# A change to a kernel

A Trainium2 kernel in raw Bass. Each change is traced through the code before it is run; then its result is given, and at the end why.

## The inputs

From the reference program:

~~~python
kernel_name = 'mk_xattn_ffn_d1_seqx_r4_77f853'
~~~

The reference program's inputs, by name, type and shape:

~~~text
x: float32 [8, 256, 256]
ctx_1024: float32 [8, 256, 256]
mask_BxS2_ik1: int32 [8, 256]
L0_ffn_w1_w: float32 [1024, 256]
L0_ffn_w1_s: float32 [1024]
L0_ffn_w2_w: float32 [1024, 256]
L0_ffn_w2_s: float32 [1024]
L0_ffn_h1_w: float32 [1024, 1024]
L0_ffn_h1_s: float32 [1024]
L0_ffn_h2_w: float32 [1024, 1024]
L0_ffn_h2_s: float32 [1024]
L0_ffn_w3_w: float32 [256, 1024]
L0_ffn_w3_s: float32 [256]
~~~

## The kernel

This version passes the check below. Parts that the changes do not touch are left out, as marked.

~~~python
from contextlib import ExitStack
import concourse.bass as bass
from concourse import mybir
F32 = mybir.dt.float32
F32R = mybir.dt.float32r
BF16 = mybir.dt.bfloat16
I32 = mybir.dt.int32
U16 = mybir.dt.uint16
ALU = mybir.AluOpType
ACT = mybir.ActivationFunctionType
AXIS = mybir.AxisListType
P = 128
BATCH, SEQ, EMB, HID = 8, 256, 256, 1024
PAIR = 2
TOK = PAIR * SEQ
TILES = BATCH // PAIR
ROWS = TOK // P
EC = EMB // P
HC = HID // P
KEYS = P + SEQ
EPS = 1e-5
SCALE = float(EMB) ** -0.5
MASKED = -5.0e35
FLOOR = -1.0e35
PIECE = 1024
GU_P = 2 * EC * HID // PIECE
H_P = HC * HID // PIECE
DOWN_P = HC * EMB // PIECE
PIECES = GU_P + 2 * H_P + DOWN_P
HID1_CHUNKS = ((0, 3), (3, 5), (5, 8))
HID2_CHUNKS = ((0, 3), (3, 5), (5, 8))
GATE_UP_A, GATE_UP_B, GATE_UP_C, HID1A, HID1B, HID1C, HID2A, HID2B, LAST = range(9)
FLAG_ENDS = (1, 2, 4, 7, 9, 12, 15, 17, PIECES)
FLAG_PIECES = tuple(zip((0, *FLAG_ENDS), FLAG_ENDS))
RING = 6
CH = 3 * HC
FIRST_ROWS = (1, 0, 3, 2)
def xattn_ffn(nc, x, ctx_rows_d, ctx_cols_d, mask_d, weights_d, scales_d, down_scale_d, out):
    staged_d = nc.dram_tensor("weights_staged", [PIECES, P, PIECE], F32).ap()
    x_v = x.rearrange("(t r p) d -> t p r d", p=P, r=ROWS)
    ctx_v = ctx_rows_d.rearrange("(t r p) d -> t p r d", p=P, r=ROWS)
    out_v = out.rearrange("(t r p) d -> t p r d", p=P, r=ROWS)
    stack = ExitStack()
    with stack:
        def sb(name, shape, dt=F32):
            return stack.enter_context(nc.sbuf_tensor(name, shape, dt))
        def sem(name):
            return stack.enter_context(nc.semaphore(name))
# ... lines 49 to 53 left out
        x_in = sb("x_in", [P, ROWS, EMB])
        x_attn = sb("x_attn", [P, ROWS, EMB])
        residual = sb("residual", [P, ROWS, EMB])
        ctx_rows = sb("ctx_rows", [P, ROWS, EMB])
        ctx_cols = sb("ctx_cols", [P, EC, TOK])
        mask = sb("mask", [P, PAIR, KEYS])
        work = sb("work", [P, ROWS * EMB])
        turned = sb("turned", [P, EC * TOK])
# ... lines 62 to 65 left out
        ident = sb("ident", [P, P])
        tri = sb("tri", [P, PAIR, P])
# ... lines 68 to 73 left out
        mean_var = sb("mean_var", [P, ROWS, 2])
        var_eps = sb("var_eps", [P, ROWS])
        rstd = sb("rstd", [P, ROWS])
        minus_half = sb("minus_half", [P, ROWS])
        row_max = sb("row_max", [P, ROWS])
        neg_max = sb("neg_max", [P, ROWS])
        row_sum = sb("row_sum", [P, ROWS])
# ... lines 81 to 83 left out
        xn = work[:].rearrange("p (r d) -> p r d", r=ROWS)
        probs = work[:, 0:PAIR * KEYS].rearrange("p (b k) -> p b k", b=PAIR)
        q_cols = turned[:].rearrange("p (b c t) -> p b c t", b=PAIR, c=EC)
        test_out = scaled[:].rearrange("p n d -> p (n d)").bitcast(BF16)
        xn_first = act32[:, 0:2].rearrange("p n (r d) -> p (n r) d", d=EMB)
        first_pieces = [h_hi[1][:, 2 * n:2 * n + 2].rearrange("p c t -> p (c t)") for n in range(2)]
        raw_pieces = [gate[:].rearrange("p n t -> p (n t)"), residual[:].rearrange("p r d -> p (r d)")]
        probs_t = turned[:, 0:PAIR * KEYS].rearrange("p (b k) -> p b k", b=PAIR)
        gate_scale, up_scale, h1_scale, h2_scale = (scales[:, n] for n in range(4))
        att = [stack.enter_context(nc.psum_tensor(f"att{n}", [P, 512], F32)) for n in range(2)]
        ring = [stack.enter_context(nc.psum_tensor(f"ring{n}", [P, 512], F32)) for n in range(RING)]
        first_bank = [ring[0], ring[1], att[0], att[1]]
        staged = [sem(f"staged{n}") for n in range(PIECES)]
        loaded = [sem(f"loaded{n}") for n in range(PIECES)]
        scales_in = sem("scales_in")
        down_scale_in = sem("down_scale_in")
        x_loaded = [sem(f"x_loaded{b}") for b in range(PAIR)]
        ctx_cols_in = sem("ctx_cols_in")
        ctx_rows_in = sem("ctx_rows_in")
        mask_loaded = sem("mask_loaded")
        out_stored = sem("out_stored")
        ident_made = sem("ident_made")
        idle_made = sem("idle_made")
        tri_made = sem("tri_made")
        pool_step = sem("pool_step")
        rstd_ready = sem("rstd_ready")
        ones_made = sem("ones_made")
# ... lines 111 to 121 left out
        moments = sem("moments")
        xn_ready = sem("xn_ready")
        maxed = sem("maxed")
        mask_step = sem("mask_step")
        mask_made = sem("mask_made")
        neg_ready = sem("neg_ready")
        inv_ready = sem("inv_ready")
# ... lines 129 to 141 left out
        gate_mm = sem("gate_mm")
        raw_in = [sem(f"raw_in{n}") for n in range(2)]
        first_copied = sem("first_copied")
        first_stats = sem("first_stats")
        first_moments = sem("first_moments")
        first_rstd = sem("first_rstd")
        first_dev = [sem(f"first_dev{r}") for r in range(ROWS)]
        first_turned = sem("first_turned")
        first_q = [sem(f"first_q{r}") for r in range(ROWS)]
        first_scores = [sem(f"first_scores{r}") for r in range(ROWS)]
        first_maxed = sem("first_maxed")
# ... lines 153 to 171 left out
        def probs_cols(r):
            return slice(0, P) if r % 2 == 0 else slice(P, KEYS)
        def key_cols(q):
            return slice(0, P) if q == 0 else slice(P, KEYS)
        block = stack.enter_context(nc.Block())
        @block.sync
        def _(sp):
            def load_queries(t):
                for b in range(PAIR):
                    rows = slice(2 * b, 2 * b + 2)
                    sp.dma_start(x_in[:, rows], x_v[t][:, rows]).then_inc(x_loaded[b], 16)
            def load_keys(t):
                sp.dma_start(ctx_cols[:], ctx_cols_d[t]).then_inc(ctx_cols_in, 16)
            def load_mask(t):
                sp.dma_start(mask[:, :, P:KEYS].bitcast(I32), mask_d[t].partition_broadcast(P)).then_inc(mask_loaded, 16)
            def load_values(t):
                sp.dma_start(ctx_rows[:], ctx_v[t]).then_inc(ctx_rows_in, 16)
            def load_next(t):
                sp.wait_ge(x_attn_done, ROWS * t)
                load_queries(t)
                load_keys(t)
                load_mask(t)
                load_values(t)
            def stage(n):
                sp.dma_start(staged_d[n], weights_d[n]).then_inc(staged[n], 16)
# ... lines 197 to 203 left out
            def load_raw(n):
                sp.dma_start(raw_pieces[n], weights_d[n]).then_inc(raw_in[n], 16)
            load_queries(0)
            load_mask(0)
            load_keys(0)
            load_raw(0)
            load_values(0)
            load_raw(1)
            stage(2)
# ... lines 213 to 239 left out
        def _(pool):
            steps = [0]
            def chain(ins):
                ins.then_inc(pool_step, 1)
                steps[0] += 1
                pool.wait_ge(pool_step, steps[0])
            chain(nc.gpsimd.memset(ident[:], 0.0))
            nc.gpsimd.affine_select(out=ident[:], in_=ident[:], compare_op=ALU.not_equal, fill=1.0, base=0,
                                    pattern=[[-1, P]], channel_multiplier=1).then_inc(ident_made, 1)
            chain(nc.gpsimd.memset(minus_half[:], -0.5))
            chain(nc.gpsimd.memset(tri[:], 0.0))
            chain(nc.gpsimd.affine_select(out=tri[:], in_=tri[:], compare_op=ALU.is_ge, fill=MASKED, base=0,
                                          pattern=[[0, PAIR], [-1, P]], channel_multiplier=1))
            nc.gpsimd.memset(ones[:], 1.0).then_inc(ones_made, 1)
            def make_mask(t):
                pool.wait_ge(mask_loaded, 16 * (t + 1))
                chain(nc.gpsimd.tensor_scalar(mask[:, :, P:KEYS], mask[:, :, P:KEYS].bitcast(I32), 0.0, MASKED,
                                              ALU.is_equal, ALU.mult))
                nc.gpsimd.tensor_tensor(mask[:, :, 2 * P:KEYS], mask[:, :, 2 * P:KEYS], tri[:], op=ALU.add
                                        ).then_inc(mask_made, 1)
                nc.gpsimd.tensor_tensor(mask[:, :, 0:P], mask[:, :, P:2 * P], tri[:], op=ALU.add
                                        ).then_inc(mask_made, 1)
            def rstd_of(cols):
                chain(nc.gpsimd.tensor_scalar(var_eps[:, cols], mean_var[:, cols, 1], 1.0, EPS, ALU.mult, ALU.add))
                return nc.gpsimd.tensor_tensor(rstd[:, cols], var_eps[:, cols], minus_half[:, cols], op=ALU.pow)
            def make_rstd(t, norm):
                pool.wait_ge(moments, ROWS * (2 * (t - 1) + norm + 1))
                rstd_of(slice(0, ROWS)).then_inc(rstd_ready, 1)
            def first_rstd_of(rows, count):
                pool.wait_ge(first_moments, count)
                rstd_of(slice(min(rows), max(rows) + 1)).then_inc(first_rstd, len(rows))
            def first_weights(n):
                pool.wait_ge(raw_in[n], 16)
                nc.gpsimd.tensor_copy(first_pieces[n], raw_pieces[n]).then_inc(first_copied, 1)
            make_mask(0)
            first_rstd_of((0, 1), 2)
            first_rstd_of((2, 3), 4)
            first_weights(0)
            first_rstd_of((1,), 5)
            first_rstd_of((0,), 6)
            first_weights(1)
            first_rstd_of((2, 3), 8)
# ... lines 282 to 286 left out
        def _(act):
            def test_piece(n, piece=None, landed=None):
                act.wait_ge(landed or loaded[n], 16)
                if n:
                    act.wait_ge(low_summed, n)
                low = (weights[:, n] if piece is None else piece).bitcast(U16)[:, 0:2 * PIECE:2]
                nc.scalar.activation(test_out, low, ACT.Copy, accum_out=low_sums[:, n:n + 1]
                                     ).then_inc(low_summed, 1)
# ... lines 295 to 299 left out
            def first_deviation(r, count):
                act.wait_ge(first_moments, count)
                nc.scalar.activation(xn[:, r], x_in[:, r], ACT.Identity, bias=mean_var[:, r, 0:1], scale=-1.0
                                     ).then_inc(first_dev[r], 1)
            def first_queries(r):
                act.wait_ge(first_turned, FIRST_ROWS.index(r) + 1)
                b, q = divmod(r, 2)
                nc.scalar.activation(q_cols[:, b, :, q * P:(q + 1) * P],
                                     first_bank[r][:, 0:EMB].rearrange("p (c t) -> p c t", c=EC), ACT.Copy,
                                     scale=-SCALE).then_inc(first_q[r], 1)
            def first_exponentials(r):
                act.wait_ge(first_neg[r], 1)
                cols = probs[:, r // 2, probs_cols(r)]
                nc.scalar.activation(cols, cols, ACT.Exp, bias=neg_max[:, r:r + 1], scale=rstd[:, r:r + 1],
                                     accum_out=row_sum[:, r:r + 1]).then_inc(first_probs[r], 1)
            def first_evacuate_probs(r):
                act.wait_ge(first_probs_turned[r], 1)
                cols = probs_cols(r)
                nc.scalar.activation(probs_t[:, r // 2, cols], first_bank[r][:, cols], ACT.Copy
                                     ).then_inc(first_probs_t[r], 1)
            def first_split(r):
                act.wait_ge(first_xn_turned[r], 1)
                nc.scalar.activation(xn_hi[:, :, r * P:(r + 1) * P],
                                     first_bank[r][:, 0:EMB].rearrange("p (c t) -> p c t", c=EC), ACT.Copy
                                     ).then_inc(first_xn_hi[r], 1)
# ... lines 325 to 366 left out
            def tile(t, tests=None, more=True):
                tests = tests or {}
                first_layer(t, tests.get("first layer", []))
                for layer in range(2):
                    for c in range(HC):
                        gelu(t, layer, c)
                        if (layer, c) == (0, 1):
                            set_residual(t)
                        for n in tests.get((layer, c), []):
                            test_piece(n)
                        if more and (layer, c) == (0, HID1_CHUNKS[1][1] - 1):
                            evacuate_q(t + 1)
                        if more and (layer, c) == (0, HC - 1):
                            exponentials(t + 1)
                if more:
                    split_xn(t + 1)
                    load_table(1, ACT.Silu)
            def load_table(n, function):
                nc.scalar.activation(table_out[:, n:n + 1], zero_col[:], function)
            act.wait_ge(down_free, ROWS)
            load_table(0, ACT.Exp)
            first_deviation(1, 1)
            first_queries(1)
            first_queries(0)
            first_deviation(3, 3)
            first_deviation(2, 4)
            first_exponentials(1)
            first_exponentials(0)
            first_evacuate_probs(0)
            test_piece(0, raw_pieces[0], raw_in[0])
            first_exponentials(3)
            first_evacuate_probs(3)
            test_piece(1, raw_pieces[1], raw_in[1])
            first_exponentials(2)
            first_split(1)
            first_evacuate_probs(2)
            first_split(0)
            load_table(1, ACT.Silu)
            first_split(3)
            first_split(2)
            for n in range(*FLAG_PIECES[GATE_UP_C]):
                test_piece(n)
            act.wait_ge(scales_in, 16)
            tests = {"first layer": list(range(*FLAG_PIECES[HID1A]))}
            after = ((0, 0), (0, 0), (0, 1), (0, 1), (0, 2), (0, 3), (0, 4), (0, 5), (0, 6), (0, 7),
# ... lines 412 to 419 left out
        def _(dve):
            def norm_stats(r, src):
                nc.vector.bn_stats(out=stats[:, r], in_=src[:, r]).then_inc(stats_step, 1)
            def wait_stats(t, norm, r):
                dve.wait_ge(stats_step, ROWS * (2 * (t - 1) + norm) + r + 1)
            def norm_moments(r):
                nc.vector.bn_aggr(out=mean_var[:, r], in_=stats[:, r]).then_inc(moments, 1)
# ... lines 427 to 432 left out
                nc.vector.tensor_scalar(xn[:, r], src[:, r], mean_var[:, r, 0:1], factor,
                                        ALU.subtract, ALU.mult).then_inc(xn_ready, 1)
            def wait_scores(t):
                dve.wait_ge(mask_made, 2 * (t + 1))
                dve.wait_ge(rstd_ready, 2 * t - 1)
                dve.wait_ge(scores_done, PAIR * t)
            def mask_and_max(t, b):
# ... lines 440 to 472 left out
            def lo_part(t, n, buf, c):
                nc.vector.tensor_tensor(h_lo[buf][:, c], act32[:, n % 3], h_hi[buf][:, c].bitcast(F32),
                                        op=ALU.subtract).then_inc(split, 1)
            def first_moments_of(r, src, count):
                nc.vector.bn_stats(out=stats[:, r], in_=src[:, r]).then_inc(first_stats, 1)
                dve.wait_ge(first_stats, count)
                nc.vector.bn_aggr(out=mean_var[:, r], in_=stats[:, r]).then_inc(first_moments, 1)
            def first_deviation(r, count):
                dve.wait_ge(first_moments, count)
                nc.vector.tensor_scalar(xn[:, r], x_in[:, r], mean_var[:, r, 0:1], -1.0, ALU.subtract, ALU.mult
                                        ).then_inc(first_dev[r], 1)
            def first_queries(r):
                dve.wait_ge(first_turned, FIRST_ROWS.index(r) + 1)
                b, q = divmod(r, 2)
                nc.vector.tensor_scalar(q_cols[:, b, :, q * P:(q + 1) * P],
                                        first_bank[r][:, 0:EMB].rearrange("p (c t) -> p c t", c=EC), -SCALE, None,
                                        ALU.mult).then_inc(first_q[r], 1)
            def first_max(r):
                dve.wait_ge(first_scores[r], 1)
                nc.vector.tensor_tensor_reduce(out=probs[:, r // 2, probs_cols(r)],
                                               in0=first_bank[r][:, 0:(r % 2 + 1) * P],
                                               in1=mask[:, r // 2, probs_cols(r)], scale=1.0, scalar=FLOOR,
                                               op0=ALU.add, op1=ALU.max, accum_out=row_max[:, r:r + 1]
                                               ).then_inc(first_maxed, 1)
                dve.wait_ge(first_maxed, FIRST_ROWS.index(r) + 1)
                nc.vector.scalar_tensor_tensor(out=neg_max[:, r:r + 1], in0=row_max[:, r:r + 1], scalar=-1.0,
                                               in1=rstd[:, r:r + 1], op0=ALU.mult, op1=ALU.mult
                                               ).then_inc(first_neg[r], 1)
            def first_evacuate_probs(r):
                dve.wait_ge(first_probs_turned[r], 1)
                cols = probs_cols(r)
                nc.vector.tensor_copy(probs_t[:, r // 2, cols], first_bank[r][:, cols]).then_inc(first_probs_t[r], 1)
            def first_inverse(rows, count):
                for r in rows:
                    dve.wait_ge(first_probs[r], 1)
                cols = slice(min(rows), max(rows) + 1)
                nc.vector.reciprocal(inv_sum[:, cols], row_sum[:, cols]).then_inc(first_inv, 1)
                dve.wait_ge(first_inv, count)
            def first_attention(r, count):
                dve.wait_ge(first_attended[r], 1)
                nc.vector.scalar_tensor_tensor(out=x_attn[:, r], in0=first_bank[r][:, 0:EMB], scalar=inv_sum[:, r:r + 1],
                                               in1=x_in[:, r], op0=ALU.mult, op1=ALU.add).then_inc(x_attn_done, 1)
                dve.wait_ge(x_attn_done, FIRST_ROWS.index(r) + 1)
                first_moments_of(r, x_attn, count)
            def first_normalise(r, count):
                dve.wait_ge(first_rstd, count)
                nc.vector.tensor_scalar(xn_first[:, r], x_attn[:, r], mean_var[:, r, 0:1], rstd[:, r:r + 1],
                                        ALU.subtract, ALU.mult).then_inc(first_xn[r], 1)
            def first_split(r):
                dve.wait_ge(first_xn_hi[r], 1)
                toks = slice(r * P, (r + 1) * P)
                nc.vector.tensor_tensor(xn_lo[:, :, toks], first_bank[r][:, 0:EMB].rearrange("p (c t) -> p c t", c=EC),
                                        xn_hi[:, :, toks].bitcast(F32), op=ALU.subtract).then_inc(xn_split, 1)
            def take_flag(flag):
                dve.wait_ge(flag_mm, flag + 1)
                nc.vector.tensor_reduce(seg_flags[0:1, flag:flag + 1], flag_bank(flag)[0:1], axis=AXIS.X, op=ALU.add
                                        ).then_inc(flag_ready, 1)
# ... lines 530 to 610 left out
            nc.vector.memset(zero_col[:], 0.0).then_inc(down_free, ROWS)
            nc.vector.memset(h_lo[0][:, 0].bitcast(F32), 0.0).then_inc(idle_made, 1)
            dve.wait_ge(x_loaded[0], 16)
            first_moments_of(1, x_in, 1)
            first_moments_of(0, x_in, 2)
            first_deviation(0, 2)
            dve.wait_ge(x_loaded[1], 16)
            first_moments_of(3, x_in, 3)
            first_moments_of(2, x_in, 4)
            dve.wait_ge(mask_made, 2)
            dve.wait_ge(first_rstd, 2)
            first_max(1)
            first_max(0)
            first_queries(3)
            first_queries(2)
            first_evacuate_probs(1)
            dve.wait_ge(first_rstd, 4)
            first_max(3)
            first_inverse((0, 1), 1)
            first_attention(1, 5)
            first_attention(0, 6)
            first_max(2)
            first_normalise(1, 5)
            first_split(1)
            first_normalise(0, 6)
            first_inverse((2, 3), 2)
            first_split(0)
            take_flag(GATE_UP_A)
            first_attention(3, 7)
            first_attention(2, 8)
            take_flag(GATE_UP_B)
            for r in (3, 2):
                first_normalise(r, 8)
            for r in (3, 2):
                first_split(r)
            dve.wait_ge(scales_in, 16)
# ... lines 647 to 651 left out
        def _(pe):
# ... lines 653 to 658 left out
                            ins = nc.tensor.transpose(att[b][:, at:at + P], xn[:, r, c * P:(c + 1) * P], ident[:])
                    ins.then_inc(done, 1)
            def scores(t):
                pe.wait_ge(ctx_cols_in, 16 * (t + 1))
                for b in range(PAIR):
                    pe.wait_ge(q_evacuated, PAIR * (t - 1) + b + 1)
                    for q in range(2):
                        cols = key_cols(q)
                        for c in range(EC):
                            ins = nc.tensor.matmul(att[b][:, cols], q_cols[:, b, c, q * P:(q + 1) * P],
                                                   ctx_cols[:, c, b * SEQ:b * SEQ + (q + 1) * P],
                                                   start=(c == 0), stop=(c == EC - 1))
                    ins.then_inc(scores_done, 1)
            def turn_probs(t, b):
                pe.wait_ge(probs_ready, ROWS * (t - 1) + 2 * b + 2)
                for n in range(KEYS // P):
                    ins = nc.tensor.transpose(att[b][:, n * P:(n + 1) * P], probs[:, b, n * P:(n + 1) * P],
                                              ident[:])
                ins.then_inc(probs_turned, 1)
# ... lines 678 to 716 left out
            def hidden(t, layer, chunks, dt):
                src = layer % 2
                for c in chunks:
                    if c == 0 and layer == 0:
                        pe.wait_ge(gated, HC * t + HC - 2)
                    elif c == 0:
                        pe.wait_ge(gelu_done, 2 * HC * t + HC - RING + 1)
                    elif c >= RING:
                        pe.wait_ge(gelu_done, 2 * HC * t + HC * layer + c - RING + 1)
                    bank = ring[(2 * HC + HC * layer + c) % RING]
                    for k in range(HC):
                        if c == 0:
                            pe.wait_ge(split, CH * t + HC * layer + k + 1)
                        w = weights[:, GU_P + H_P * layer + c, k * P:(k + 1) * P].bitcast(dt)
                        for part in (h_hi[src], h_lo[src]):
                            ins = nc.tensor.matmul(bank[:], w, part[:, k].bitcast(dt),
                                                   start=(k == 0 and part is h_hi[src]),
                                                   stop=(k == HC - 1 and part is h_lo[src]))
                    ins.then_inc(hid_mm, 1)
# ... lines 736 to 753 left out
            def segment(flag, products):
                pe.wait_ge(flag_ready, flag + 1)
                if flag in (GATE_UP_A, GATE_UP_B):
                    pe.wait_ge(first_copied, flag + 1)
                value = pe.value_load(seg_flags[0:1, flag:flag + 1].bitcast(I32), min_val=0, max_val=2**31 - 1)
                with pe.If(value == 0):
                    products(F32R)
                with pe.Else():
                    products(F32)
            def sum_flag(flag):
                first, end = FLAG_PIECES[flag]
                pe.wait_ge(low_summed, end)
                nc.tensor.matmul(flag_bank(flag), ones[:], low_sums[:, first:end], start=True, stop=True
                                 ).then_inc(flag_mm, 1)
            def first_tile():
                gate_up = lambda flag, chunks, b=None: segment(flag, lambda dt: gate_and_up(0, chunks, dt, b))
                hid1 = lambda flag, *chunks: segment(flag, lambda dt: hidden(0, 0, chunks, dt))
                hid2 = lambda flag, *chunks: segment(flag, lambda dt: hidden(0, 1, chunks, dt))
                gate_up(GATE_UP_A, (0, 1), 0)
                sum_flag(GATE_UP_B)
                gate_up(GATE_UP_B, (2,), 0)
                first_turn_xn(3)
                first_turn_xn(2)
                gate_up(GATE_UP_A, (0, 1), 1)
                gate_up(GATE_UP_B, (2,), 1)
                gate_up(GATE_UP_B, (3,))
                sum_flag(GATE_UP_C)
                gate_up(GATE_UP_C, (4, 5))
                sum_flag(HID1A)
                gate_up(GATE_UP_C, (6, 7))
# ... lines 784 to 838 left out
            def stay_busy(n):
                for _ in range(n):
                    nc.tensor.matmul(ring[RING - 1][:], h_lo[0][:, 0, 0:P], h_lo[0][:, 0], start=True, stop=True)
            def first_turn(r):
                pe.wait_ge(first_dev[r], 1)
                for c in range(EC):
                    ins = nc.tensor.transpose(first_bank[r][:, c * P:(c + 1) * P], xn[:, r, c * P:(c + 1) * P], ident[:])
                ins.then_inc(first_turned, 1)
            def first_score(r):
                b, q = divmod(r, 2)
                pe.wait_ge(first_q[r], 1)
                for c in range(EC):
                    ins = nc.tensor.matmul(first_bank[r][:, 0:(q + 1) * P], q_cols[:, b, c, q * P:(q + 1) * P],
                                           ctx_cols[:, c, b * SEQ:b * SEQ + (q + 1) * P],
                                           start=(c == 0), stop=(c == EC - 1))
                ins.then_inc(first_scores[r], 1)
            def first_turn_probs(r):
                cols = probs_cols(r)
                pe.wait_ge(first_probs[r], 1)
                for at in range(cols.start, cols.stop, P):
                    ins = nc.tensor.transpose(first_bank[r][:, at:at + P], probs[:, r // 2, at:at + P], ident[:])
                ins.then_inc(first_probs_turned[r], 1)
            def first_attend(r):
                b, q = divmod(r, 2)
                cols = probs_cols(r)
                pe.wait_ge(first_probs_t[r], 1)
                for k in range(q + 1):
                    at = cols.start + k * P
                    ins = nc.tensor.matmul(first_bank[r][:, 0:EMB], probs_t[:, b, at:at + P], ctx_rows[:, 2 * b + k],
                                           start=(k == 0), stop=(k == q))
                ins.then_inc(first_attended[r], 1)
            def first_turn_xn(r):
                pe.wait_ge(first_xn[r], 1)
                for c in range(EC):
                    ins = nc.tensor.transpose(first_bank[r][:, c * P:(c + 1) * P], xn_first[:, r, c * P:(c + 1) * P],
                                              ident[:])
                ins.then_inc(first_xn_turned[r], 1)
            pe.wait_ge(idle_made, 1)
            stay_busy(7)
            pe.wait_ge(ident_made, 1)
            first_turn(1)
            first_turn(0)
            pe.wait_ge(ctx_cols_in, 16)
            first_score(1)
            first_score(0)
            first_turn(3)
            first_turn(2)
            stay_busy(2)
            first_turn_probs(1)
            first_score(3)
            first_turn_probs(0)
            pe.wait_ge(ctx_rows_in, 16)
            first_attend(1)
            first_score(2)
            first_attend(0)
            first_turn_probs(3)
            stay_busy(2)
            first_attend(3)
            stay_busy(4)
            first_turn_xn(1)
            first_turn_probs(2)
            stay_busy(2)
            first_turn_xn(0)
            first_attend(2)
            pe.wait_ge(ones_made, 1)
            sum_flag(GATE_UP_A)
            first_tile()
            for t in range(1, TILES - 1):
                tile(t)
            tile(TILES - 1, more=False)
def kernel(**inputs):
# ... lines 910 to 912 left out
    def chunked(w, chunks):
        w = np.asarray(w)
        return w.reshape(chunks, -1, w.shape[1] // P, P).transpose(0, 3, 2, 1)
    x = np.asarray(inputs["x"]).reshape(BATCH * SEQ, EMB)
    ctx = np.asarray(inputs["ctx_1024"])
    key_mask = np.asarray(inputs["mask_BxS2_ik1"])
    gate_up = np.stack([chunked(inputs["L0_ffn_w1_w"], HC), chunked(inputs["L0_ffn_w2_w"], HC)], axis=2)
    gate_up = gate_up.reshape(GU_P, 2, P, PIECE // 2).transpose(0, 2, 1, 3).reshape(GU_P, P, PIECE)
    hidden = [chunked(inputs[f"L0_ffn_h{n}_w"], HC).reshape(H_P, P, PIECE) for n in (1, 2)]
    down = chunked(inputs["L0_ffn_w3_w"], 1).reshape(P, DOWN_P, PIECE).transpose(1, 0, 2)
    scales = np.stack([np.asarray(inputs[f"L0_ffn_{n}_s"]).reshape(HC, P).T for n in ("w1", "w2", "h1", "h2")], axis=1)
    arrays = {
        "in_x": x,
        "in_ctx_rows": ctx.reshape(BATCH * SEQ, EMB),
        "in_ctx_cols": ctx.reshape(TILES, TOK, EC, P).transpose(0, 3, 2, 1),
        "in_mask": key_mask.reshape(TILES, PAIR, SEQ),
        "in_weights": np.concatenate([gate_up, *hidden, down]),
        "in_scales": scales,
# ... lines 931 to 934 left out
    args = [nc.dram_tensor(k, a.shape, mybir.dt.from_np(a.dtype), kind="ExternalInput").ap() for k, a in arrays.items()]
    out = nc.dram_tensor("out_dram", (BATCH * SEQ, EMB), F32, kind="ExternalOutput").ap()
# ... lines 937 to 940 left out
~~~

## The check

Each version is built for the chip and then run in the instruction-level simulator with its race detector on. The run must end, and the outputs must be finite and agree with the reference within bounds. A version can fail by a data race, a semaphore race, a deadlock, NaN or inf, wrong values, a read of memory that it has not written, or a refusal by the build. The simulator fills memory that was never written with NaN and refuses most reads of bytes that still belong to an earlier tile. The race detector takes semaphore waits and drains, with what follows from them, as order. Queue order serves between TensorE's matmuls and transposes, except in the row-tile case below; on another engine it does not order a compute instruction's write after an earlier compute instruction's read, whatever the distance. It also counts as data races, when nothing orders them, two engines on one PSUM bank and 32-partition quadrant, reads included; two matmuls from different row tiles of one tiling mode into one bank and quadrant; and two Pool instructions in which different Q7 cores both read or both write the same 16 partitions, the cores being counted from each operand's start partition. A wait on an engine's compute instruction covers its earlier compute instructions. Most reads of SBUF or PSUM bytes last written under another tensor's name are refused, padding included.

## Change 1, to the kernel above

~~~diff
--- before.py
+++ after.py
@@ -20,7 +20,7 @@
 KEYS = P + SEQ
 EPS = 1e-5
 SCALE = float(EMB) ** -0.5
-MASKED = -5.0e35
+MASKED = -2.0 ** 118
 FLOOR = -1.0e35
 PIECE = 1024
 GU_P = 2 * EC * HID // PIECE
@@ -37,8 +37,6 @@
 FIRST_ROWS = (1, 0, 3, 2)
 def xattn_ffn(nc, x, ctx_rows_d, ctx_cols_d, mask_d, weights_d, scales_d, down_scale_d, out):
     staged_d = nc.dram_tensor("weights_staged", [PIECES, P, PIECE], F32).ap()
-    x_v = x.rearrange("(t r p) d -> t p r d", p=P, r=ROWS)
-    ctx_v = ctx_rows_d.rearrange("(t r p) d -> t p r d", p=P, r=ROWS)
     out_v = out.rearrange("(t r p) d -> t p r d", p=P, r=ROWS)
     stack = ExitStack()
     with stack:
@@ -55,7 +53,7 @@
         x_attn = sb("x_attn", [P, ROWS, EMB])
         residual = sb("residual", [P, ROWS, EMB])
         ctx_rows = sb("ctx_rows", [P, ROWS, EMB])
-        ctx_cols = sb("ctx_cols", [P, EC, TOK])
+        ctx_cols = sb("ctx_cols", [P, PAIR, EC, SEQ])
         mask = sb("mask", [P, PAIR, KEYS])
         work = sb("work", [P, ROWS * EMB])
         turned = sb("turned", [P, EC * TOK])
@@ -74,6 +72,7 @@
         mean_var = sb("mean_var", [P, ROWS, 2])
         var_eps = sb("var_eps", [P, ROWS])
         rstd = sb("rstd", [P, ROWS])
+        neg_rstd = sb("neg_rstd", [P, ROWS])
         minus_half = sb("minus_half", [P, ROWS])
         row_max = sb("row_max", [P, ROWS])
         neg_max = sb("neg_max", [P, ROWS])
@@ -85,6 +84,10 @@
         probs = work[:, 0:PAIR * KEYS].rearrange("p (b k) -> p b k", b=PAIR)
         q_cols = turned[:].rearrange("p (b c t) -> p b c t", b=PAIR, c=EC)
         test_out = scaled[:].rearrange("p n d -> p (n d)").bitcast(BF16)
+        first_mask = test_out[0:1, 0:PAIR * SEQ].rearrange("p (b k) -> p b k", b=PAIR)
+        first_ones = test_out[0:1, 512:512 + P]
+        first_tri = test_out[:, 640:640 + P]
+        first_ident = test_out[:, 768:768 + P]
         xn_first = act32[:, 0:2].rearrange("p n (r d) -> p (n r) d", d=EMB)
         first_pieces = [h_hi[1][:, 2 * n:2 * n + 2].rearrange("p c t -> p (c t)") for n in range(2)]
         raw_pieces = [gate[:].rearrange("p n t -> p (n t)"), residual[:].rearrange("p r d -> p (r d)")]
@@ -93,18 +96,18 @@
         att = [stack.enter_context(nc.psum_tensor(f"att{n}", [P, 512], F32)) for n in range(2)]
         ring = [stack.enter_context(nc.psum_tensor(f"ring{n}", [P, 512], F32)) for n in range(RING)]
         first_bank = [ring[0], ring[1], att[0], att[1]]
+        first_turn_bank = [ring[3], ring[2], ring[3], ring[2]]
         staged = [sem(f"staged{n}") for n in range(PIECES)]
         loaded = [sem(f"loaded{n}") for n in range(PIECES)]
         scales_in = sem("scales_in")
         down_scale_in = sem("down_scale_in")
         x_loaded = [sem(f"x_loaded{b}") for b in range(PAIR)]
-        ctx_cols_in = sem("ctx_cols_in")
+        ctx_cols_in = [sem(f"ctx_cols_in{b}") for b in range(PAIR)]
         ctx_rows_in = sem("ctx_rows_in")
         mask_loaded = sem("mask_loaded")
         out_stored = sem("out_stored")
         ident_made = sem("ident_made")
         idle_made = sem("idle_made")
-        tri_made = sem("tri_made")
         pool_step = sem("pool_step")
         rstd_ready = sem("rstd_ready")
         ones_made = sem("ones_made")
@@ -122,7 +125,6 @@
         moments = sem("moments")
         xn_ready = sem("xn_ready")
         maxed = sem("maxed")
-        mask_step = sem("mask_step")
         mask_made = sem("mask_made")
         neg_ready = sem("neg_ready")
         inv_ready = sem("inv_ready")
@@ -142,6 +144,8 @@
         gate_mm = sem("gate_mm")
         raw_in = [sem(f"raw_in{n}") for n in range(2)]
         first_copied = sem("first_copied")
+        first_consts = sem("first_consts")
+        first_masked = sem("first_masked")
         first_stats = sem("first_stats")
         first_moments = sem("first_moments")
         first_rstd = sem("first_rstd")
@@ -179,13 +183,14 @@
             def load_queries(t):
                 for b in range(PAIR):
                     rows = slice(2 * b, 2 * b + 2)
-                    sp.dma_start(x_in[:, rows], x_v[t][:, rows]).then_inc(x_loaded[b], 16)
+                    sp.dma_start(x_in[:, rows], x[t, b]).then_inc(x_loaded[b], 16)
             def load_keys(t):
-                sp.dma_start(ctx_cols[:], ctx_cols_d[t]).then_inc(ctx_cols_in, 16)
+                for b in range(PAIR):
+                    sp.dma_start(ctx_cols[:, b], ctx_cols_d[t, b]).then_inc(ctx_cols_in[b], 16)
             def load_mask(t):
                 sp.dma_start(mask[:, :, P:KEYS].bitcast(I32), mask_d[t].partition_broadcast(P)).then_inc(mask_loaded, 16)
             def load_values(t):
-                sp.dma_start(ctx_rows[:], ctx_v[t]).then_inc(ctx_rows_in, 16)
+                sp.dma_start(ctx_rows[:], ctx_rows_d[t]).then_inc(ctx_rows_in, 16)
             def load_next(t):
                 sp.wait_ge(x_attn_done, ROWS * t)
                 load_queries(t)
@@ -204,8 +209,8 @@
             def load_raw(n):
                 sp.dma_start(raw_pieces[n], weights_d[n]).then_inc(raw_in[n], 16)
             load_queries(0)
-            load_mask(0)
             load_keys(0)
+            sp.wait_ge(x_loaded[0], 16)
             load_raw(0)
             load_values(0)
             load_raw(1)
@@ -246,10 +251,14 @@
             chain(nc.gpsimd.memset(ident[:], 0.0))
             nc.gpsimd.affine_select(out=ident[:], in_=ident[:], compare_op=ALU.not_equal, fill=1.0, base=0,
                                     pattern=[[-1, P]], channel_multiplier=1).then_inc(ident_made, 1)
+            pool.wait_ge(ident_made, 1)
             chain(nc.gpsimd.memset(minus_half[:], -0.5))
             chain(nc.gpsimd.memset(tri[:], 0.0))
             chain(nc.gpsimd.affine_select(out=tri[:], in_=tri[:], compare_op=ALU.is_ge, fill=MASKED, base=0,
                                           pattern=[[0, PAIR], [-1, P]], channel_multiplier=1))
+            nc.gpsimd.memset(first_ones, 1.0).then_inc(first_consts, 1)
+            nc.gpsimd.tensor_copy(first_tri, tri[:, 0]).then_inc(first_consts, 1)
+            nc.gpsimd.tensor_copy(first_ident, ident[:]).then_inc(first_consts, 1)
             nc.gpsimd.memset(ones[:], 1.0).then_inc(ones_made, 1)
             def make_mask(t):
                 pool.wait_ge(mask_loaded, 16 * (t + 1))
@@ -267,15 +276,27 @@
                 rstd_of(slice(0, ROWS)).then_inc(rstd_ready, 1)
             def first_rstd_of(rows, count):
                 pool.wait_ge(first_moments, count)
-                rstd_of(slice(min(rows), max(rows) + 1)).then_inc(first_rstd, len(rows))
+                cols = slice(min(rows), max(rows) + 1)
+                if count > ROWS:
+                    rstd_of(cols).then_inc(first_rstd, 1)
+                else:
+                    chain(rstd_of(cols))
+                    nc.gpsimd.tensor_scalar(neg_rstd[:, cols], rstd[:, cols], -1.0, 0.0, ALU.mult, ALU.add
+                                            ).then_inc(first_rstd, 1)
+            def first_mask_of(b):
+                if b == 0:
+                    pool.wait_ge(mask_loaded, 16)
+                nc.gpsimd.tensor_scalar(first_mask[:, b], mask[0:1, b, 0:SEQ].bitcast(I32), 0.0, MASKED,
+                                        ALU.is_equal, ALU.mult).then_inc(first_masked, 1)
             def first_weights(n):
                 pool.wait_ge(raw_in[n], 16)
                 nc.gpsimd.tensor_copy(first_pieces[n], raw_pieces[n]).then_inc(first_copied, 1)
-            make_mask(0)
+            first_mask_of(0)
+            first_mask_of(1)
             first_rstd_of((0, 1), 2)
             first_rstd_of((2, 3), 4)
+            first_rstd_of((1,), 5)
             first_weights(0)
-            first_rstd_of((1,), 5)
             first_rstd_of((0,), 6)
             first_weights(1)
             first_rstd_of((2, 3), 8)
@@ -305,12 +326,11 @@
                 act.wait_ge(first_turned, FIRST_ROWS.index(r) + 1)
                 b, q = divmod(r, 2)
                 nc.scalar.activation(q_cols[:, b, :, q * P:(q + 1) * P],
-                                     first_bank[r][:, 0:EMB].rearrange("p (c t) -> p c t", c=EC), ACT.Copy,
+                                     first_turn_bank[r][:, 0:EMB].rearrange("p (c t) -> p c t", c=EC), ACT.Copy,
                                      scale=-SCALE).then_inc(first_q[r], 1)
             def first_exponentials(r):
                 act.wait_ge(first_neg[r], 1)
-                cols = probs[:, r // 2, probs_cols(r)]
-                nc.scalar.activation(cols, cols, ACT.Exp, bias=neg_max[:, r:r + 1], scale=rstd[:, r:r + 1],
+                nc.scalar.activation(probs[:, r // 2, probs_cols(r)], first_bank[r][:, 0:(r % 2 + 1) * P], ACT.Exp, bias=neg_max[:, r:r + 1], scale=rstd[:, r:r + 1],
                                      accum_out=row_sum[:, r:r + 1]).then_inc(first_probs[r], 1)
             def first_evacuate_probs(r):
                 act.wait_ge(first_probs_turned[r], 1)
@@ -383,29 +403,30 @@
                     load_table(1, ACT.Silu)
             def load_table(n, function):
                 nc.scalar.activation(table_out[:, n:n + 1], zero_col[:], function)
+            act.dma_start(mask[0:1, :, 0:SEQ].bitcast(I32), mask_d[0:1]).then_inc(mask_loaded, 16)
             act.wait_ge(down_free, ROWS)
             load_table(0, ACT.Exp)
             first_deviation(1, 1)
+            first_deviation(0, 2)
             first_queries(1)
             first_queries(0)
-            first_deviation(3, 3)
             first_deviation(2, 4)
+            first_queries(3)
             first_exponentials(1)
             first_exponentials(0)
-            first_evacuate_probs(0)
             test_piece(0, raw_pieces[0], raw_in[0])
             first_exponentials(3)
             first_evacuate_probs(3)
+            first_exponentials(2)
+            first_evacuate_probs(2)
             test_piece(1, raw_pieces[1], raw_in[1])
-            first_exponentials(2)
             first_split(1)
-            first_evacuate_probs(2)
             first_split(0)
             load_table(1, ACT.Silu)
+            test_piece(2)
             first_split(3)
             first_split(2)
-            for n in range(*FLAG_PIECES[GATE_UP_C]):
-                test_piece(n)
+            test_piece(3)
             act.wait_ge(scales_in, 16)
             tests = {"first layer": list(range(*FLAG_PIECES[HID1A]))}
             after = ((0, 0), (0, 0), (0, 1), (0, 1), (0, 2), (0, 3), (0, 4), (0, 5), (0, 6), (0, 7),
@@ -433,7 +454,7 @@
                 nc.vector.tensor_scalar(xn[:, r], src[:, r], mean_var[:, r, 0:1], factor,
                                         ALU.subtract, ALU.mult).then_inc(xn_ready, 1)
             def wait_scores(t):
-                dve.wait_ge(mask_made, 2 * (t + 1))
+                dve.wait_ge(mask_made, 2 * t)
                 dve.wait_ge(rstd_ready, 2 * t - 1)
                 dve.wait_ge(scores_done, PAIR * t)
             def mask_and_max(t, b):
@@ -473,8 +494,9 @@
             def lo_part(t, n, buf, c):
                 nc.vector.tensor_tensor(h_lo[buf][:, c], act32[:, n % 3], h_hi[buf][:, c].bitcast(F32),
                                         op=ALU.subtract).then_inc(split, 1)
-            def first_moments_of(r, src, count):
+            def first_stats_of(r, src):
                 nc.vector.bn_stats(out=stats[:, r], in_=src[:, r]).then_inc(first_stats, 1)
+            def first_moments_of(r, count):
                 dve.wait_ge(first_stats, count)
                 nc.vector.bn_aggr(out=mean_var[:, r], in_=stats[:, r]).then_inc(first_moments, 1)
             def first_deviation(r, count):
@@ -485,18 +507,16 @@
                 dve.wait_ge(first_turned, FIRST_ROWS.index(r) + 1)
                 b, q = divmod(r, 2)
                 nc.vector.tensor_scalar(q_cols[:, b, :, q * P:(q + 1) * P],
-                                        first_bank[r][:, 0:EMB].rearrange("p (c t) -> p c t", c=EC), -SCALE, None,
+                                        first_turn_bank[r][:, 0:EMB].rearrange("p (c t) -> p c t", c=EC), -SCALE, None,
                                         ALU.mult).then_inc(first_q[r], 1)
             def first_max(r):
                 dve.wait_ge(first_scores[r], 1)
-                nc.vector.tensor_tensor_reduce(out=probs[:, r // 2, probs_cols(r)],
-                                               in0=first_bank[r][:, 0:(r % 2 + 1) * P],
-                                               in1=mask[:, r // 2, probs_cols(r)], scale=1.0, scalar=FLOOR,
-                                               op0=ALU.add, op1=ALU.max, accum_out=row_max[:, r:r + 1]
-                                               ).then_inc(first_maxed, 1)
-                dve.wait_ge(first_maxed, FIRST_ROWS.index(r) + 1)
-                nc.vector.scalar_tensor_tensor(out=neg_max[:, r:r + 1], in0=row_max[:, r:r + 1], scalar=-1.0,
-                                               in1=rstd[:, r:r + 1], op0=ALU.mult, op1=ALU.mult
+                nc.vector.tensor_reduce(row_max[:, r:r + 1], first_bank[r][:, 0:(r % 2 + 1) * P], axis=AXIS.X,
+                                        op=ALU.max).then_inc(first_maxed, 1)
+            def first_neg_max(r, count):
+                dve.wait_ge(first_maxed, count)
+                nc.vector.scalar_tensor_tensor(out=neg_max[:, r:r + 1], in0=row_max[:, r:r + 1], scalar=FLOOR,
+                                               in1=neg_rstd[:, r:r + 1], op0=ALU.max, op1=ALU.mult
                                                ).then_inc(first_neg[r], 1)
             def first_evacuate_probs(r):
                 dve.wait_ge(first_probs_turned[r], 1)
@@ -508,12 +528,13 @@
                 cols = slice(min(rows), max(rows) + 1)
                 nc.vector.reciprocal(inv_sum[:, cols], row_sum[:, cols]).then_inc(first_inv, 1)
                 dve.wait_ge(first_inv, count)
-            def first_attention(r, count):
+            def first_attention(r):
                 dve.wait_ge(first_attended[r], 1)
                 nc.vector.scalar_tensor_tensor(out=x_attn[:, r], in0=first_bank[r][:, 0:EMB], scalar=inv_sum[:, r:r + 1],
                                                in1=x_in[:, r], op0=ALU.mult, op1=ALU.add).then_inc(x_attn_done, 1)
+            def first_attention_stats(r):
                 dve.wait_ge(x_attn_done, FIRST_ROWS.index(r) + 1)
-                first_moments_of(r, x_attn, count)
+                first_stats_of(r, x_attn)
             def first_normalise(r, count):
                 dve.wait_ge(first_rstd, count)
                 nc.vector.tensor_scalar(xn_first[:, r], x_attn[:, r], mean_var[:, r, 0:1], rstd[:, r:r + 1],
@@ -611,36 +632,51 @@
             nc.vector.memset(zero_col[:], 0.0).then_inc(down_free, ROWS)
             nc.vector.memset(h_lo[0][:, 0].bitcast(F32), 0.0).then_inc(idle_made, 1)
             dve.wait_ge(x_loaded[0], 16)
-            first_moments_of(1, x_in, 1)
-            first_moments_of(0, x_in, 2)
-            first_deviation(0, 2)
+            first_stats_of(1, x_in)
+            first_stats_of(0, x_in)
+            first_moments_of(1, 1)
+            first_moments_of(0, 2)
             dve.wait_ge(x_loaded[1], 16)
-            first_moments_of(3, x_in, 3)
-            first_moments_of(2, x_in, 4)
-            dve.wait_ge(mask_made, 2)
+            first_stats_of(3, x_in)
+            first_stats_of(2, x_in)
+            first_moments_of(3, 3)
+            first_moments_of(2, 4)
+            first_deviation(3, 3)
+            first_max(1)
+            dve.wait_ge(first_rstd, 1)
+            first_neg_max(1, 1)
+            first_queries(2)
+            first_max(0)
+            first_neg_max(0, 2)
             dve.wait_ge(first_rstd, 2)
-            first_max(1)
-            first_max(0)
-            first_queries(3)
-            first_queries(2)
+            first_max(3)
             first_evacuate_probs(1)
-            dve.wait_ge(first_rstd, 4)
-            first_max(3)
+            first_neg_max(3, 3)
+            first_max(2)
+            first_evacuate_probs(0)
+            first_neg_max(2, 4)
             first_inverse((0, 1), 1)
-            first_attention(1, 5)
-            first_attention(0, 6)
-            first_max(2)
-            first_normalise(1, 5)
+            first_attention(1)
+            first_attention_stats(1)
+            first_moments_of(1, 5)
+            first_attention(0)
+            first_attention_stats(0)
+            first_moments_of(0, 6)
+            take_flag(GATE_UP_A)
+            first_normalise(1, 3)
+            first_inverse((2, 3), 2)
+            first_attention(3)
+            first_normalise(0, 4)
+            first_attention_stats(3)
             first_split(1)
-            first_normalise(0, 6)
-            first_inverse((2, 3), 2)
+            first_attention(2)
+            first_moments_of(3, 7)
             first_split(0)
-            take_flag(GATE_UP_A)
-            first_attention(3, 7)
-            first_attention(2, 8)
+            first_attention_stats(2)
+            first_moments_of(2, 8)
             take_flag(GATE_UP_B)
             for r in (3, 2):
-                first_normalise(r, 8)
+                first_normalise(r, 5)
             for r in (3, 2):
                 first_split(r)
             dve.wait_ge(scales_in, 16)
@@ -659,14 +695,14 @@
                             ins = nc.tensor.transpose(att[b][:, at:at + P], xn[:, r, c * P:(c + 1) * P], ident[:])
                     ins.then_inc(done, 1)
             def scores(t):
-                pe.wait_ge(ctx_cols_in, 16 * (t + 1))
                 for b in range(PAIR):
+                    pe.wait_ge(ctx_cols_in[b], 16 * (t + 1))
                     pe.wait_ge(q_evacuated, PAIR * (t - 1) + b + 1)
                     for q in range(2):
                         cols = key_cols(q)
                         for c in range(EC):
                             ins = nc.tensor.matmul(att[b][:, cols], q_cols[:, b, c, q * P:(q + 1) * P],
-                                                   ctx_cols[:, c, b * SEQ:b * SEQ + (q + 1) * P],
+                                                   ctx_cols[:, b, c, 0:(q + 1) * P],
                                                    start=(c == 0), stop=(c == EC - 1))
                     ins.then_inc(scores_done, 1)
             def turn_probs(t, b):
@@ -770,14 +806,13 @@
                 hid1 = lambda flag, *chunks: segment(flag, lambda dt: hidden(0, 0, chunks, dt))
                 hid2 = lambda flag, *chunks: segment(flag, lambda dt: hidden(0, 1, chunks, dt))
                 gate_up(GATE_UP_A, (0, 1), 0)
-                sum_flag(GATE_UP_B)
-                gate_up(GATE_UP_B, (2,), 0)
                 first_turn_xn(3)
                 first_turn_xn(2)
+                gate_up(GATE_UP_B, (2,), 0)
                 gate_up(GATE_UP_A, (0, 1), 1)
                 gate_up(GATE_UP_B, (2,), 1)
+                sum_flag(GATE_UP_C)
                 gate_up(GATE_UP_B, (3,))
-                sum_flag(GATE_UP_C)
                 gate_up(GATE_UP_C, (4, 5))
                 sum_flag(HID1A)
                 gate_up(GATE_UP_C, (6, 7))
@@ -841,16 +876,25 @@
                     nc.tensor.matmul(ring[RING - 1][:], h_lo[0][:, 0, 0:P], h_lo[0][:, 0], start=True, stop=True)
             def first_turn(r):
                 pe.wait_ge(first_dev[r], 1)
+                if r >= 2:
+                    pe.wait_ge(first_q[r - 2], 1)
                 for c in range(EC):
-                    ins = nc.tensor.transpose(first_bank[r][:, c * P:(c + 1) * P], xn[:, r, c * P:(c + 1) * P], ident[:])
+                    ins = nc.tensor.transpose(first_turn_bank[r][:, c * P:(c + 1) * P], xn[:, r, c * P:(c + 1) * P], ident[:])
                 ins.then_inc(first_turned, 1)
+            def first_mask_in(b):
+                pe.wait_ge(first_masked, b + 1)
+                for q in (1, 0):
+                    bank = first_bank[2 * b + q]
+                    nc.tensor.matmul(bank[:, 0:(q + 1) * P], first_ones, first_mask[:, b, 0:(q + 1) * P],
+                                     start=True, stop=False)
+                    nc.tensor.matmul(bank[:, q * P:(q + 1) * P], first_ident, first_tri, start=False, stop=False)
             def first_score(r):
                 b, q = divmod(r, 2)
+                pe.wait_ge(ctx_cols_in[b], 16)
                 pe.wait_ge(first_q[r], 1)
                 for c in range(EC):
                     ins = nc.tensor.matmul(first_bank[r][:, 0:(q + 1) * P], q_cols[:, b, c, q * P:(q + 1) * P],
-                                           ctx_cols[:, c, b * SEQ:b * SEQ + (q + 1) * P],
-                                           start=(c == 0), stop=(c == EC - 1))
+                                           ctx_cols[:, b, c, 0:(q + 1) * P], start=False, stop=(c == EC - 1))
                 ins.then_inc(first_scores[r], 1)
             def first_turn_probs(r):
                 cols = probs_cols(r)
@@ -874,34 +918,36 @@
                                               ident[:])
                 ins.then_inc(first_xn_turned[r], 1)
             pe.wait_ge(idle_made, 1)
-            stay_busy(7)
+            stay_busy(6)
             pe.wait_ge(ident_made, 1)
+            pe.wait_ge(first_consts, 3)
+            first_mask_in(0)
             first_turn(1)
+            first_mask_in(1)
             first_turn(0)
-            pe.wait_ge(ctx_cols_in, 16)
             first_score(1)
-            first_score(0)
             first_turn(3)
             first_turn(2)
-            stay_busy(2)
+            first_score(0)
+            first_score(3)
             first_turn_probs(1)
-            first_score(3)
+            first_score(2)
             first_turn_probs(0)
             pe.wait_ge(ctx_rows_in, 16)
             first_attend(1)
-            first_score(2)
-            first_attend(0)
-            first_turn_probs(3)
-            stay_busy(2)
-            first_attend(3)
-            stay_busy(4)
-            first_turn_xn(1)
-            first_turn_probs(2)
-            stay_busy(2)
-            first_turn_xn(0)
-            first_attend(2)
             pe.wait_ge(ones_made, 1)
             sum_flag(GATE_UP_A)
+            stay_busy(1)
+            first_turn_probs(3)
+            first_attend(0)
+            first_attend(3)
+            first_turn_probs(2)
+            first_turn_xn(1)
+            first_attend(2)
+            stay_busy(1)
+            sum_flag(GATE_UP_B)
+            first_turn_xn(0)
+            stay_busy(3)
             first_tile()
             for t in range(1, TILES - 1):
                 tile(t)
@@ -913,7 +959,7 @@
     def chunked(w, chunks):
         w = np.asarray(w)
         return w.reshape(chunks, -1, w.shape[1] // P, P).transpose(0, 3, 2, 1)
-    x = np.asarray(inputs["x"]).reshape(BATCH * SEQ, EMB)
+    x = np.asarray(inputs["x"]).reshape(TILES, PAIR, PAIR, P, EMB).transpose(0, 1, 3, 2, 4)
     ctx = np.asarray(inputs["ctx_1024"])
     key_mask = np.asarray(inputs["mask_BxS2_ik1"])
     gate_up = np.stack([chunked(inputs["L0_ffn_w1_w"], HC), chunked(inputs["L0_ffn_w2_w"], HC)], axis=2)
@@ -923,8 +969,8 @@
     scales = np.stack([np.asarray(inputs[f"L0_ffn_{n}_s"]).reshape(HC, P).T for n in ("w1", "w2", "h1", "h2")], axis=1)
     arrays = {
         "in_x": x,
-        "in_ctx_rows": ctx.reshape(BATCH * SEQ, EMB),
-        "in_ctx_cols": ctx.reshape(TILES, TOK, EC, P).transpose(0, 3, 2, 1),
+        "in_ctx_rows": ctx.reshape(TILES, ROWS, P, EMB).transpose(0, 2, 1, 3),
+        "in_ctx_cols": ctx.reshape(TILES, PAIR, SEQ, EC, P).transpose(0, 1, 4, 3, 2),
         "in_mask": key_mask.reshape(TILES, PAIR, SEQ),
         "in_weights": np.concatenate([gate_up, *hidden, down]),
         "in_scales": scales,
~~~

### Trace

1. The diff in order.
- `MASKED` becomes -2^118. Row views of `x` and the context move to host transposes. `ctx_cols` becomes [P, PAIR, EC, SEQ].
- `neg_rstd` is new. Four bf16 views (`first_mask`, `first_ones`, `first_tri`, `first_ident`) lie inside `test_out`, that is `scaled`.
- `first_turn_bank` uses ring3/ring2. `ctx_cols_in` splits by b; `tri_made` and `mask_step` go; `first_consts` and `first_masked` are added.
- SP drops the tile-0 mask load and waits on `x_loaded[0]`. Pool makes constants, the small mask and `neg_rstd`.
- ACT issues the mask DMA, takes deviation 0 and query 3, and reads Exp input from PSUM. DVE is reordered; its max is a plain reduction.
- PE adds mask matmuls, scores with `start=False`, and reorders turns, flags and fillers. Host arrays are permuted.

2. Host layouts. `x` becomes [t, b, p, q, d], so `x[t, b]` is [128, 2, 256], matching `x_in[:, rows]`. Context rows become [t, p, r, d]. Context columns become [t, b, p, c, s], so `ctx_cols_d[t, b]` is [128, 2, 256]. Both score loops read `ctx_cols[:, b, c, 0:(q + 1) * P]`, the same keys as before.

3. Is the small mask landed and consumed correctly? ACT issues `mask[0:1, :, 0:SEQ]` with +16, and Pool waits for 16. It reads int32 and writes 0 or -2^118, exact in bf16. Tile 1's DMA adds another 16 only after `x_attn_done` reaches 4. That follows the row scores, which follow `first_masked`, so neither the bytes nor the count race. `mask_made` now has 2 increments for tile 1, matching `2 * t`.

4. Do the bf16 constants survive until use? Offsets are 0:512, 512:640, 640:768 and 768:896 of `test_out`. PE waits `first_consts` 3 and `first_masked` 1 then 2. The overwriter is `test_piece(0)`, whose output is the whole `test_out`. ACT reaches it after `first_exponentials(1)`, hence after `first_neg[1]`, DVE's max, and `first_scores[1]`. PE issued `first_mask_in(1)` before that score. The overwrite is ordered after the readers of all four views, and after Pool's writes.

5. The mask arithmetic. For r=1, ones x mask writes columns 0:256 with `start=True`; ident x tri adds at 128:256; scores accumulate over 0:256. For r=0 all three cover 0:128. `ident.T @ tri` gives tri[m, n], MASKED for n greater than m. The Trainium skill's PSUM page says a first matmul clears the bits of its bank and the rest add where bits are set. Each row has its own bank (ring0, ring1, att0, att1). Turns now write ring2/ring3 and filler writes ring5, so no clear intrudes. The K=1 and K=128 matmuls differ in array height but are not different row tiles of one mode. The bf16 operands are in SBUF and output is fp32.

6. Is the extreme value finite? Double masking gives -2^119, about -6.6e35. `neg_max` is max(row_max, -1e35) times `neg_rstd`; ordinary rows yield minus max times rstd. A wholly masked value still has a large negative exponent argument and gives 0. For ordinary rstd near 1 there is no overflow.

7. Turn banks. Order is r=1 ring2, r=0 ring3, r=3 ring2, r=2 ring3. `first_turn(3)` waits `first_q[1]` and `first_turn(2)` waits `first_q[0]`, the readers of the same banks. Query waits are 1, 2, 3, 4. Later gate work in ring2/ring3 comes behind scores 3 and 2, which waited on `first_q`.

8. Aliases in `work`. xn rows start at 0, 256, 512, 768. Exp for r=1 writes 128:384, over rows 0 and 1; PE turned both before score 1. Exp r=0 writes 0:128. Exp r=3 writes 512:768, row 2; turn 2 precedes score 3. Exp r=2 writes 384:512, row 1. All ordered.

9. Aliases in `turned`. Evacuating r=1 writes 128:384 over b=0 queries. `first_turn_probs(1)` follows score 0 and score 3 on PE, so both b=0 scores are complete. Evacuating r=3 writes 512:768 over b=1 queries, including row 2. Could score 2 still read them? `first_score(2)` precedes `first_turn_probs(3)`, closing it. Row 2 writes 384:512 in finished b=0 bytes.

10. Counts. `first_rstd` receives one each: pair 0 to 1, pair 1 to 2, row 1 to 3, row 0 to 4, pair 1 to 5. DVE waits 1, 2, 3, 4, 5. Stats go 1, 0, 3, 2 twice; moments wait 1 to 8 in that order. `first_maxed` waits 1 to 4. `chain(rstd_of(cols))` orders rstd before `neg_rstd`.

11. DVE queue order does not order a write after a read. Does bn_stats for row 1 at count 5 race with the old bn_aggr reading `stats`? DVE waited `first_moments` 3 in deviation 3, covering rows 1 and 0, and `first_rstd` 2, behind Pool's wait for moments 4, covering rows 3 and 2. Pool's old `mean_var` reads are covered by `first_rstd`. ACT's reads of rstd are behind Exp, which precedes attention.

12. Deadlock walk. ACT dev 1, 0 lead to PE turns 1, 0 and queries 1, 0. DVE deviation 3 precedes its wait for score 1; ACT deviation 2 precedes query 3. PE passes score 1, turns 3 and 2, scores 0 and 3. DVE max 1, query 2, max 0, max 3 and evacuation 1 can proceed. Score 2 follows turn_probs 1. `sum_flag(GATE_UP_A)` needs only test 0, after Exp 1 and 0. Evacuations 3 and 2 precede `test_piece(1)`, and `sum_flag(GATE_UP_B)` follows attend 2. DVE then reaches split 0 and flag B; normalise 3, 2 releases the turns in `first_tile`. Tests 2 and 3 cover flag C's pieces. No cycle appears among printed waits; loaders are partly left out.

13. Exp reads bank r directly after `first_neg[r]`, which follows DVE's read of that bank. PE returns to it only after `first_probs[r]`. Thus the new PSUM reader has no overlapping engine.

14. `flag_bank` and `gate_and_up` are left out. `stay_busy(1)` after `sum_flag(GATE_UP_A)` writes ring5, and flag C now precedes `gate_up(GATE_UP_B, (3,))`. Whether a flag shares those banks cannot be decided from printed lines; this stays an open risk.

15. Forecast. The riskiest new access is the constants inside `test_out`, closed by PE's mask matmuls preceding `first_scores[1]`, which ACT's overwrite depends on. The printed waits cover the reordered accesses. The remaining danger is a bank conflict through the unseen flag bank; a pass is the likelier result.

Verdict before the run: it passes the check (chance of passing: 72 in 100).

### Result

The version passed the check. It also gave the right result on a Trainium2 chip.

## Why change 1 passed

A near version deadlocked:

~~~text
DeadlockException: Deadlock detected!
simulate(): machine quiescent with 60 timeline(s) still parked — deadlock:
  core 0 I-136: parked on SemWait { wait: SyncWait { sync_type: semaphore, id: 177, ant_name: Some("x_attn_done"), wait_mode: sem_ge_imm, wait_value: Some(8), wait_reg: None }, receive_overhead_ns: 0 }
  core 0 I-2433: parked on SemWait { wait: SyncWait { sync_type: semaphore, id: 181, ant_name: Some("split"), wait_mode: sem_ge_imm, wait_value: Some(16), wait_reg: None }, receive_overhead_ns: 29 }
[cut]
~~~

From that version to this one:

~~~diff
--- before.py
+++ after.py
@@ -455,5 +455,5 @@
                                         ALU.subtract, ALU.mult).then_inc(xn_ready, 1)
             def wait_scores(t):
-                dve.wait_ge(mask_made, 2 * (t + 1))
+                dve.wait_ge(mask_made, 2 * t)
                 dve.wait_ge(rstd_ready, 2 * t - 1)
                 dve.wait_ge(scores_done, PAIR * t)
~~~

The place that could most easily break is the `mask_made` count across the tile boundary. The change drops `make_mask(0)`. Its replacement `first_mask_of` increments `first_masked`, so `mask_made` starts at 0 after tile 0. Each `make_mask(t)` adds 2, so the total after tile t is 2t. `dve.wait_ge(mask_made, 2 * t)` asks for exactly that: 2 at tile 1. The earlier kernel could ask for `2 * (t + 1)`, because `make_mask(0)` supplied the first 2.

The near version kept `2 * (t + 1)`. At tile 1, DVE needs 4 and only 2 can arrive. The next 2 come from `make_mask(2)`, which needs the third mask load. `load_next(2)` waits for `x_attn_done` 4 · 2 = 8, which needs DVE to finish attention for tile 1. That closes a cycle.

The message shows `x_attn_done` parked at 8. It also shows `split` parked at 16, which is PE's wait in `hidden` for t=0, layer 1, k=7. The DVE wait itself is likely in the cut part of the message.

The deciding rule, that a wait cannot exceed the increments reachable before it, comes from the code. The message agrees with it.

The trace in hindsight. The deciding step is 3: "`mask_made` now has 2 increments for tile 1, matching `2 * t`". It closes the real risk in one sentence, but does not follow the cycle that a larger threshold would form through `load_next(2)`. Step 12 walks tile 0 only.

The recounts of banks, aliases, `first_rstd` 1 to 5 and the stats counts hold.

Step 14 rested on the left-out `flag_bank` and `gate_and_up` and left a bank conflict open. The simulator pass settles that doubt for the checker. The chip run shows a right result there. Step 12 left the loaders open, and the completed run settles them.

To carry over. When a change moves the first tile off a shared semaphore's producer, recount every later tile's wait on that semaphore, and check whether the next increment depends on the waiting engine's own progress.
